# A change to a kernel

A Trainium2 kernel in raw Bass. Each change is traced through the code before it is run; then its result is given, and at the end why.

## The inputs

From the reference program:

~~~python
kernel_name = 'mk_conv_attn_hybrid_d2_conv_nchw256_r2_8558f2'
~~~

The reference program's inputs, by name, type and shape:

~~~text
x: float32 [8, 128, 32, 32]
L0_conv_dw_w: float32 [128, 1, 3, 3]
L0_conv_dw_b: float32 [128]
L0_conv_om_w: float32 [216, 128]
L0_conv_om_b: float32 [216]
L0_conv_vp_w: float32 [128, 128]
L0_conv_vp_b: float32 [128]
L0_conv_op_w: float32 [128, 128]
L1_attn_Wq: float32 [128, 256]
L1_attn_bq: float32 [256]
L1_attn_Wk: float32 [128, 256]
L1_attn_bk: float32 [256]
L1_attn_Wv: float32 [128, 128]
L1_attn_bv: float32 [128]
L1_attn_Wo: float32 [128, 128]
L1_attn_bo: float32 [128]
L1_attn_rel_bias: float32 [8, 65]
L1_attn_ln1_g: float32 [128]
L1_attn_ln1_b: float32 [128]
L1_attn_W_lin: float32 [128, 128]
L1_attn_b_lin: float32 [128]
L1_attn_ln2_g: float32 [128]
L1_attn_ln2_b: float32 [128]
L1_ffn_Wr: float32 [128, 8]
L1_ffn_br: float32 [8]
L1_ffn_ln_g: float32 [8, 128]
L1_ffn_ln_b: float32 [8, 128]
L1_ffn_W1: float32 [8, 128, 512]
L1_ffn_b1: float32 [8, 512]
L1_ffn_W2: float32 [8, 512, 128]
L1_ffn_b2: float32 [8, 128]
~~~

## The kernel

This version passes the check below. Parts that the changes do not touch are left out, as marked.

~~~python
from contextlib import ExitStack
import concourse.bass as bass
from concourse import mybir
ALU = mybir.AluOpType
ACT = mybir.ActivationFunctionType
AX = mybir.AxisListType
F32 = mybir.dt.float32
I32 = mybir.dt.int32
BF16 = mybir.dt.bfloat16
U32 = mybir.dt.uint32
P = 128
IMAGES, SIDE = 8, 32
PIX = SIDE * SIDE
TOK = IMAGES * PIX
CH = 512
HALF = SIDE // 2
NCH = TOK // CH
TPC = CH // P
GROUPS, CG, K = 8, 16, 9
GK = GROUPS * K
WIN5 = 25
PAD3, PAD5 = SIDE + 2, SIDE + 4
HEADS, DK, DV = 8, 32, 16
REACH = 32
QB = 32
QW = QB + 2 * REACH
UB = 4
EXPERTS, HID = 8, 512
HC = HID // P
NEG = -1e9
REGION = TOK + P
BLOCKS = 2 * TOK // P + EXPERTS
# ... lines 33 to 36 left out
NBX = 8
EPS = 1e-5
def sb(nc, st, name, shape, dt=F32):
    return st.enter_context(nc.sbuf_tensor(name, shape, dt))
def ps(nc, st, name, shape=(P, CH), dt=F32):
    return st.enter_context(nc.psum_tensor(name, list(shape), dt))
def sem(nc, st, name):
    return st.enter_context(nc.semaphore(name))
def front(nc, d, X, VP, OM, flag):
    with ExitStack() as st:
# ... lines 47 to 63 left out
        ahead = sb(nc, st, "f_ahead", [P, 1])
# ... lines 65 to 72 left out
        p_dw = [ps(nc, st, f"f_pdw{h}") for h in range(2)]
        p_stat = p_dw[0]
        p_val = [ps(nc, st, f"f_pval{h}") for h in range(2)]
        p_om = [ps(nc, st, f"f_pom{h}") for h in range(4)]
# ... lines 77 to 99 left out
        with nc.Block() as block:
# ... lines 101 to 115 left out
            def _(act):
                act.wait_ge(cleared, 4)
                act.activation(ahead[:], eps[:], ACT.Sqrt)
# ... lines 119 to 122 left out
                def image(n, j):
# ... lines 124 to 130 left out
                    for h in range(2):
                        act.wait_ge(val_done, n * 2 + h + 1)
                        act.activation(
                            VP[:, bass.ds(n, 1), 2 + h * HALF:2 + (h + 1) * HALF, 2:2 + SIDE]
                            .rearrange("p o a b -> p (o a) b"),
                            p_val[h][:].rearrange("p (a b) -> p a b", a=HALF),
# ... lines 137 to 139 left out
            def _(dve):
# ... lines 141 to 144 left out
                for n in range(IMAGES):
                    dve.wait_ge(x_in[n // 2], 32)
                    for h in range(2):
                        last = dve.bn_stats(stats[:, n, h, :], X[:, n * PIX + h * CH:n * PIX + (h + 1) * CH])
                    last.then_inc(folded, 1)
                for n in range(IMAGES):
                    dve.wait_ge(folded, n + 1)
                    last = dve.bn_aggr(mv[:, n, :], stats[:, n, :, :])
                last.then_inc(stat, 1)
# ... lines 154 to 167 left out
                def taps(n, j):
# ... lines 169 to 171 left out
                    for k in range(PT, K):
                        for h in range(2):
                            out = omin[j][:, h * CH:(h + 1) * CH].rearrange("p (a b) -> p a b", a=HALF)
                            src = xnp[j][:, k // 3 + h * HALF:k // 3 + (h + 1) * HALF, k % 3:k % 3 + SIDE]
                            if k == PT:
                                dve.wait_ge(dw_done, n * 2 + h + 1)
                                before = p_dw[h][:].rearrange("p (a b) -> p a b", a=HALF)
# ... lines 179 to 207 left out
            def _(pe):
# ... lines 209 to 217 left out
                def offsets(n, j):
                    if not isinstance(n, int) or n:
                        pe.wait_ge(om_out, n * 4)
                    for q in range(4):
                        pe.wait_ge(tap_done, n * TD + (TD - 1 + q // 2))
                        for t in range(2):
                            last = pe.matmul(p_om[q][:, t * 3 * GK:(t + 1) * 3 * GK],
                                             omin[j][:, (2 * q + t) * P:(2 * q + t + 1) * P], omT[:],
                                             start=True, stop=True)
                        last.then_inc(om_done, 1)
                def image(n, j):
                    pe.wait_ge(normed, n + 1)
                    if not isinstance(n, int) or n:
                        pe.wait_ge(val_out, n * 2)
                    for h in range(2):
                        pe.matmul(p_val[h][:], vpT[:],
                                  xnp[j][:, 1 + h * HALF:1 + (h + 1) * HALF, 1:1 + SIDE],
                                  start=True, stop=True).then_inc(val_done, 1)
                    for h in range(2):
                        if not isinstance(n, int) or n:
                            pe.wait_ge(tap_done, n * TD - TD + h + 1)
                        for k in range(PT):
                            last = pe.matmul(p_dw[h][:], diag[k][:],
                                             xnp[j][:, k // 3 + h * HALF:k // 3 + (h + 1) * HALF,
                                                    k % 3:k % 3 + SIDE],
                                             start=(k == 0), stop=(k == PT - 1))
                        last.then_inc(dw_done, 1)
                    if not isinstance(n, int) or n:
                        offsets(n - 1, 1 - j)
                images(pe, image)
                offsets(IMAGES - 1, 1)
                pe.wait_ge(stat, 6)
                pe.transpose(p_stat[0:1, 0:P], fone[:], ident[:]).then_inc(avg, 1)
def sample_fast(nc, d, X, VP, OM):
    ROWS = 3 * GROUPS * 5
    pool_taps = (1, 5, 8, 12, 15, 19, 22)
    dve_taps = [t for t in range(WIN5) if t not in pool_taps]
    TAPS = dict(a=dve_taps[1::2], b=dve_taps[0::2], c=pool_taps)
    kind = {t: k for k in TAPS for t in TAPS[k]}
    NA, NBT, NC = (len(TAPS[k]) for k in "abc")
    ND = NA + NBT
# ... lines 259 to 264 stand in the diff
        opT = sb(nc, st, "s_opT", [P, P])
        zero = sb(nc, st, "s_zero", [P, 1])
        MY = sb(nc, st, "s_MY", [P, 3, TPC, GK])
        PR = sb(nc, st, "s_PR", [P, 3, 3, TPC, GK])
        fac = sb(nc, st, "s_fac", [P, 2, 3, TPC, GK])
        rest = sb(nc, st, "s_rest", [P, TPC, 5, GROUPS * 5])
        parts = sb(nc, st, "s_parts", [P, TPC, 5, 3, GROUPS * 5], BF16)
        AT = [sb(nc, st, f"s_AT{j}", [ROWS, 5, CH], BF16) for j in range(2)]
        prod_a = [sb(nc, st, f"s_pa{i}", [P, CH]) for i in range(3)]
        prod_b = [sb(nc, st, f"s_pb{i}", [P, CH]) for i in range(3)]
# ... lines 275 to 286 stand in the diff
        cleared = sem(nc, st, "s_cleared")
        step = sem(nc, st, "s_step")
        sized = sem(nc, st, "s_sized")
        coef = sem(nc, st, "s_coef")
        high = sem(nc, st, "s_high")
        left = sem(nc, st, "s_left")
        mid = sem(nc, st, "s_mid")
        low = sem(nc, st, "s_low")
        turned = sem(nc, st, "s_turned")
        stored = sem(nc, st, "s_stored")
        bc = sem(nc, st, "s_bc")
        mul = sem(nc, st, "s_mul")
        widened = sem(nc, st, "s_widened")
        mul_c = sem(nc, st, "s_mul_c")
        summed = sem(nc, st, "s_summed")
        sum_a = sem(nc, st, "s_sum_a")
        sum_c = sem(nc, st, "s_sum_c")
        outp = sem(nc, st, "s_outp")
        resid = sem(nc, st, "s_resid")
        STEPS = 2
        def known(c):
            return isinstance(c, int)
        def chunks(eng, chunk):
            chunk(0, 0, 0)
            chunk(1, 1, 0)
            with eng.Fori(1, IMAGES - 1) as n:
                chunk(n * 2, 0, n)
                chunk(n * 2 + 1, 1, n)
            chunk(NCH - 2, 0, IMAGES - 1)
            chunk(NCH - 1, 1, IMAGES - 1)
        def window(n, h, t):
            y, x = t // 5, t % 5
            return VP[:, bass.ds(n, 1), h * HALF + y:h * HALF + y + HALF, x:x + SIDE] \
                .rearrange("p o a b -> p (o a) b")
        with nc.Block() as block:
            @block.sync
            def _(sp):
                sp.dma_start(prod_a[0][:, 0:P], d["c_ident"]).then_inc(w_in, 16)
                sp.dma_start(opT[:], d["op_wT"]).then_inc(w_in, 16)
                sp.dma_start(PR[0:ROWS].rearrange("p a b t k -> p (a b t k)")[:, 0:5 * P],
                             d["c_select"].rearrange("r b c -> r (b c)")).then_inc(w_in, 16)
            @block.gpsimd
            def _(pool):
                nc.gpsimd.memset(zero[:], 0.0).then_inc(zeroed, 1)
                def chunk(c, j, n):
                    for t in range(WIN5):
                        if kind[t] == "b" and t != TAPS["b"][0]:
                            b = TAPS["b"].index(t)
                            pool.wait_ge(mul, c * ND + dve_taps.index(t) + 1)
                            if b == 1:
                                if not known(c) or c >= 2:
# ... lines 338 to 344 left out
                        if kind[t] == "c":
                            i = TAPS["c"].index(t)
                            k = (j * NC + i) % 2
                            pool.wait_ge(widened, c * NC + i + 1)
                            if not known(c) or c * NC + i >= 2:
                                pool.wait_ge(sum_c, c * NC + i - 1)
                            nc.gpsimd.tensor_tensor(
                                prod_c[k][:].rearrange("p (a b) -> p a b", a=HALF),
                                wide[k][:].rearrange("p (a b) -> p a b", a=HALF),
                                window(n, j, t), ALU.mult).then_inc(mul_c, 1)
                chunks(pool, chunk)
            @block.scalar
            def _(act):
                act.wait_ge(w_in, 48)
                act.wait_ge(zeroed, 1)
                act.activation(ident[:], prod_a[0][:, 0:P], ACT.Copy)\
                   .then_inc(cast, 1)
                act.activation(sel[:].rearrange("p b c -> p (b c)"),
                               PR[0:ROWS].rearrange("p a b t k -> p (a b t k)")[:, 0:5 * P], ACT.Copy)\
                   .then_inc(cast, 1)
                def factors(c):
                    off = OM[:, bass.ds(c * TPC, TPC), 0:2 * GK].rearrange("p t (a k) -> p a t k", a=2)
                    if not known(c) or c:
                        act.wait_ge(step, c * STEPS)
                    act.activation(fac[:, :, 1], off, ACT.Abs).then_inc(sized, 1)
                    act.activation(fac[:, :, 0], off, ACT.Relu, scale=-1.0)
                    act.activation(fac[:, :, 2], off, ACT.Relu)
                    act.wait_ge(sized, c * 2 + 1)
                    act.activation(fac[:, :, 1], fac[:, :, 1], ACT.Copy, scale=-1.0, bias=1.0).then_inc(sized, 1)
                def take_high(c):
                    act.wait_ge(coef, c * 9 + 9)
                    if not known(c) or c:
                        act.wait_ge(turned, c * 3)
                    for t in range(TPC):
                        act.activation(parts[:, t, :, 0].rearrange("p q (g b) -> p q g b", b=5),
                                       A[:, t].rearrange("p g (q b) -> p q g b", b=5),
                                       ACT.Copy).then_inc(high, 1)
                def clear():
                    act.activation(p_A[:, 0:TPC * GROUPS * WIN5],
                                   zero[:].to_broadcast([P, TPC * GROUPS * WIN5]), ACT.Copy)\
                       .then_inc(cleared, 1)
                def take_mid(c):
                    act.wait_ge(left, c * TPC + TPC)
                    act.activation(parts[:, :, :, 1], rest[:], ACT.Copy).then_inc(mid, 1)
                    clear()
                def store_rows(c, j, r):
                    if r == 0 and (not known(c) or c >= 2):
# ... lines 392 to 398 stand in the diff
                        if ahead and t == 0:
                            take_high(c + 1)
                        if t == 2 and (not known(c) or c + 2 < NCH):
# ... lines 402 to 415 stand in the diff
                clear()
                take_high(0)
                take_mid(0)
                for r in range(3):
                    store_rows(0, 0, r)
                chunks(act, chunk)
            @block.vector
            def _(dve):
                WEIGHT_STEPS = 13
                def weights(c, k):
                    m = OM[:, bass.ds(c * TPC, TPC), 2 * GK:3 * GK]
                    b = c * STEPS
                    if k == 0:
                        dve.wait_ge(sized, c * 2 + 2)
                        dve.tensor_tensor(MY[:], fac[:, 0],
                                          m.rearrange("p (o t) k -> p o t k", o=1).to_broadcast([P, 3, TPC, GK]),
                                          ALU.mult).then_inc(step, 1)
                    elif k < 4:
                        if k == 1:
                            dve.wait_ge(step, b + 1)
                        q = k - 1
                        ins = dve.tensor_tensor(
                            PR[:, q].rearrange("p r t k -> p r (t k)"), MY[:].rearrange("p r t k -> p r (t k)"),
                            fac[:, 1, q].rearrange("p (o t) k -> p o (t k)", o=1).to_broadcast([P, 3, TPC * GK]),
                            ALU.mult)
                        if q == 2:
                            ins.then_inc(step, 1)
                    else:
                        i = k - 4
                        q, r = i // 3, i % 3
                        v = A.rearrange("p t g (a b) -> p (t g) a b", a=5)[:, :, r:r + 3, q:q + 3]
                        w = PR[:, q, r].rearrange("p t (g a b) -> p (t g) a b", a=3, b=3)
                        if i:
                            dve.wait_ge(coef, c * 9 + i)
                        else:
                            dve.wait_ge(step, b + 2)
                            dve.wait_ge(cleared, c + 1)
                        dve.tensor_tensor(v, v, w, ALU.add).then_inc(coef, 1)
                def split_rest(c):
                    dve.wait_ge(high, c * TPC + TPC)
                    for t in range(TPC):
                        dve.tensor_tensor(rest[:, t].rearrange("p q (g b) -> p q g b", b=5),
                                          A[:, t].rearrange("p g (q b) -> p q g b", b=5),
                                          parts[:, t, :, 0].rearrange("p q (g b) -> p q g b", b=5),
                                          ALU.subtract).then_inc(left, 1)
                def split_low(c):
                    dve.wait_ge(mid, c + 1)
                    dve.tensor_tensor(parts[:, :, :, 2], rest[:], parts[:, :, :, 1], ALU.subtract)\
                       .then_inc(low, 1)
                def multiply(c, n, h, t):
                    dve.wait_ge(bc, c * WIN5 + t + 1)
                    if kind[t] == "a":
                        a = TAPS["a"].index(t)
                        out = prod_a[a % 3]
                        if not known(c) or c * NA + a >= 3:
                            dve.wait_ge(sum_a, c * NA + a - 2)
                    else:
                        b = TAPS["b"].index(t)
                        out = prod_b[b % 3]
                        if b >= 3:
                            dve.wait_ge(summed, c * (NBT - 1) + max(b - 3, 1))
# ... lines 477 to 483 stand in the diff
                    cols = X[:, bass.ds(c * CH, CH)]
                    dve.tensor_tensor(cols, cols, p_out[j][:], ALU.add).then_inc(resid, 1)
                def chunk(c, j, n):
                    for t in range(WIN5):
                        if kind[t] != "c":
                            multiply(c, n, j, t)
                        if not known(c) or c + 1 < NCH:
                            if t == 1:
                                split_rest(c + 1)
                            if t == 5:
                                split_low(c + 1)
                        if (not known(c) or c + 2 < NCH) and 5 <= t < 5 + WEIGHT_STEPS:
                            weights(c + 2, t - 5)
                        if t == TAKE and (not known(c) or c):
                            residual(c - 1, 1 - j)
                dve.wait_ge(cast, 2)
                for k in range(WEIGHT_STEPS):
                    weights(0, k)
                split_rest(0)
                split_low(0)
                for k in range(WEIGHT_STEPS):
                    weights(1, k)
                chunks(dve, chunk)
                residual(NCH - 1, 1)
# ... lines 508 to 534 stand in the diff
                        a = TAPS["a"].index(t)
                        pe.wait_ge(mul, c * ND + dve_taps.index(t) + 1)
                        if a == 0 and (not known(c) or c >= 2):
                            pe.wait_ge(resid, c - 1)
                        pe.matmul(p_out[j][:], opT[:], prod_a[a % 3][:], start=(a == 0), stop=False)\
                          .then_inc(sum_a, 1)
                    else:
                        i = TAPS["c"].index(t)
                        pe.wait_ge(mul_c, c * NC + i + 1)
                        pe.matmul(p_out[j][:], opT[:], prod_c[(j * NC + i) % 2][:], start=False, stop=False)\
                          .then_inc(sum_c, 1)
                def close(c, j):
                    pe.wait_ge(summed, c * (NBT - 1) + (NBT - 1))
                    pe.matmul(p_out[j][:], opT[:], acc[j][:], start=False, stop=True).then_inc(outp, 1)
                def sums_due(c, j, t):
                    for k in "ac":
                        b = t - LAGS[k]
                        if b < 0 and kind[b + WIN5] == k and (not known(c) or c):
                            sum_up(c - 1, 1 - j, b + WIN5)
                        if 0 <= b < WIN5 and kind[b] == k:
                            sum_up(c, j, b)
                def chunk(c, j, n):
                    for t in range(WIN5):
                        spread(c, j, t)
                        sums_due(c, j, t)
                        if t in ROUNDS and (not known(c) or c + 1 < NCH):
                            turn(c + 1, ROUNDS.index(t))
                        if t == CLOSE and (not known(c) or c):
                            close(c - 1, 1 - j)
                for r in range(3):
                    turn(0, r)
                chunks(pe, chunk)
                for t in range(max(LAGS.values())):
                    for k in "ac":
                        b = t + WIN5 - LAGS[k]
                        if b < WIN5 and kind[b] == k:
                            sum_up(NCH - 1, 1, b)
                close(NCH - 1, 1)
def sample_general(nc, d, X, VP, OM, flag):
    TPI = PIX // P
    with ExitStack() as st:
# ... lines 576 to 584 left out
        AGT = sb(nc, st, "g_AGT", [P, TPI, P])
# ... lines 586 to 589 left out
        p_tr = [ps(nc, st, f"g_ptr{i}") for i in range(2)]
        p_s = ps(nc, st, "g_ps", (P, P))
        p_st = ps(nc, st, "g_pst", (P, P))
        p_o = ps(nc, st, "g_po", (P, P))
# ... lines 594 to 610 left out
        with nc.Block() as block:
# ... lines 612 to 675 left out
            def _(act):
                far = act.value_load(flag[0:1, 0:1])
                with act.If(far > 0):
                    with act.Fori(0, IMAGES) as n:
                        for h in range(2):
                            act.wait_ge(vturn, n + 1)
                            act.activation(VT[:, h * 4:h * 4 + 4].rearrange("p m c -> p (m c)"), p_tr[h][:],
                                           ACT.Copy).then_inc(vout, 1)
                        with act.Fori(0, TPI) as t:
# ... lines 685 to 691 left out
                            with act.Fori(0, GROUPS) as g:
                                cg = c * GROUPS + g
                                act.wait_ge(applied, cg)
                                for h in range(2):
                                    act.wait_ge(turned, cg * 2 + h + 1)
                                    act.activation(AGT[:, h * 4:h * 4 + 4].rearrange("p m c -> p (m c)"),
                                                   p_tr[h][:], ACT.Copy).then_inc(moved, 1)
                act.nop()
            @block.tensor
            def _(pe):
                far = pe.value_load(flag[0:1, 0:1])
                with pe.If(far > 0):
                    pe.wait_ge(w_in, 16 * (IMAGES + 5))
                    with pe.Fori(0, IMAGES) as n:
                        pe.wait_ge(image, n + 1)
                        pe.wait_ge(moved, n * (TPI * (2 + 2 * GROUPS)))
                        for m in range(TPI):
                            last = pe.transpose(p_tr[m // 4][:, (m % 4) * P:(m % 4 + 1) * P],
                                                VC[:, m * P:(m + 1) * P], ident[:])
                        last.then_inc(vturn, 1)
                        with pe.Fori(0, TPI) as t:
                            c = n * TPI + t
                            with pe.Fori(0, GROUPS) as g:
# ... lines 715 to 718 left out
                                for m in range(TPI):
                                    last = pe.transpose(p_tr[m // 4][:, (m % 4) * P:(m % 4 + 1) * P],
                                                        AG[:, m * P:(m + 1) * P], ident[:])
                                    if m % 4 == 3:
                                        last.then_inc(turned, 1)
                                pe.wait_ge(moved, c * (2 + 2 * GROUPS) + 2 + 2 * g + 2)
                                for m in range(TPI):
                                    last = pe.matmul(p_s[:, bass.ds(g * CG, CG)], AGT[:, m, :],
                                                     VT[:, m, bass.ds(g * CG, CG)],
                                                     start=(m == 0), stop=(m == TPI - 1))
                                last.then_inc(applied, 1)
# ... lines 730 to 743 left out
def within(c):
    return not isinstance(c, int) or 0 <= c < NCH
# ... lines 746 to 753 left out
def token_norm(nc, d, X, XA, const):
    LAGS = 1
    with ExitStack() as st:
        center, ones, eps = const.center, const.ones, const.eps
        sq = [sb(nc, st, f"n_sq{k}", [P, CH]) for k in range(4)]
        p_c = [ps(nc, st, f"n_pc{k}") for k in range(4)]
        p_v = [ps(nc, st, f"n_pv{k}") for k in range(4)]
# ... lines 761 to 767 left out
        with nc.Block() as block:
# ... lines 769 to 778 left out
            def _(pe):
                pe.wait_ge(w_in, 48)
                def step(s, k, h):
# ... lines 782 to 785 left out
                    if within(s):
                        if some(s, 4):
                            pe.wait_ge(written, s - 3)
                        pe.matmul(p_c[k][:], center[:], X[:, bass.ds(s * CH, CH)], start=True, stop=True)\
                          .then_inc(centered, 1)
                skewed(pe, NCH, LAGS, step, 4, 4)
            @block.scalar
            def _(act):
# ... lines 794 to 807 left out
                skewed(act, NCH, LAGS, step, 4, 4)
            @block.vector
            def _(dve):
                with dve.Fori(0, NCH // 4) as i:
                    for k in range(4):
                        c = i * 4 + k
                        dve.wait_ge(inverted, c * 2 + 2)
                        off = REACH + (k % 2) * CH
                        dve.tensor_tensor(XA[:, bass.ds(i * 2 + k // 2, 1), off:off + CH]
                                          .rearrange("p o w -> p (o w)"), p_c[k][:], sq[k][:],
                                          ALU.mult).then_inc(written, 1)
def attention(nc, d, XA, const):
    PADA = PIX + 2 * REACH
    VW = DV + 1
    NU = TOK // (UB * QB)
    NS = 2 * IMAGES
    US = NU // NS
    NB = US * UB
    NT = HEADS
    NPM = 1
    ROWS = CH + 2 * REACH
    with ExitStack() as st:
# ... lines 830 to 839 left out
        XS = [sb(nc, st, f"a_XS{j}", [P, ROWS]) for j in range(2)]
        Q = [sb(nc, st, f"a_Q{j}", [P, 2, CH]) for j in range(2)]
        KT = [sb(nc, st, f"a_KT{j}", [P, 2, PADA]) for j in range(2)]
        V = [sb(nc, st, f"a_V{j}", [QW, NB, HEADS, VW]) for j in range(2)]
        E = [sb(nc, st, f"a_E{b}", [P, NT, QW]) for b in range(2)]
# ... lines 845 to 848 left out
        OT = [sb(nc, st, f"a_OT{j}", [P, CH]) for j in range(2)]
        p_s = ps(nc, st, "a_ps", (P, 4, CH))
        p_t = ps(nc, st, "a_pt", (P, 2, NT // 2, P))
        p_m = [ps(nc, st, f"a_pm{k}") for k in range(NPM)]
        p_o = ps(nc, st, "a_po")
        toeplitz = nc.dram_tensor("toeplitz", [QB, 4, 2, QW], F32, kind="Internal").ap()
# ... lines 855 to 877 left out
        def plan(s):
            known = isinstance(s, int)
            ahead, keys, out = not known or s + 1 < NS, not known or s + 2 < NS, not known or s > 0
            return ([(0, "q", m, s + 1) for m in range(2)] * ahead + [(1, "k", m, s + 2) for m in range(2)] * keys
                    + [(2, "v", m, s + 1) for m in range(2)] * ahead + [(2, "o", 0, s - 1)] * out
                    + [(3, "v", m, s + 1) for m in range(2, 4)] * ahead)
# ... lines 884 to 890 left out
        def numbered(s, unit=None):
# ... lines 892 to 896 left out
            elif isinstance(s, int) and s == 0:
# ... lines 898 to 903 left out
            for i, item in enumerate(items):
                bank = (n0 + i) % NPM if isinstance(n0, int) else (FIRST + i) % NPM
                here = [x[1] for x in items[:i]]
                at = len(before) + i - NPM
                need = None
                if at >= 0:
                    q = kinds[at] == "q"
                    tail = kinds[at + 1:len(before) + i]
                    back = tail.count("q") if q else len(tail) - tail.count("q")
                    now = (a0 + here.count("q")) if q else (d0 + len(here) - here.count("q"))
                    need = (act_took if q else dve_took, now - back)
# ... lines 915 to 925 left out
        with nc.Block() as block:
# ... lines 927 to 960 left out
            def _(pe):
                pe.wait_ge(w_in, 16 * NW)
                pe.wait_ge(cleared, 6)
                def product(item, number, bank, need, img=None):
                    _, kind, m, s = item
# ... lines 966 to 968 left out
                    if kind in "qk":
                        w = wq if kind == "q" else wk
                        n, h = (img[kind] if img else (s // 2, s % 2))
                        src = XA[:, bass.ds(n, 1), REACH + h * CH:REACH + (h + 1) * CH] \
                            .rearrange("p o w -> p (o w)")
                        last = pe.matmul(out[:], w[:, m, :], src, start=True, stop=True)
                    elif kind == "v":
                        pe.wait_ge(staged, s + 1)
                        j = img["ring"] if img else s % 2
                        for b in range(UB):
                            at = (m * UB + b) * QB
                            last = pe.matmul(out[0:QW, b * P:(b + 1) * P], XS[j][:, at:at + QW], wv[:],
                                             start=True, stop=True)
                    else:
                        pe.wait_ge(ostored, (s + 1) * US)
                        j = (img["ring"] if img else s % 2)
                        last = pe.matmul(out[:], wo[:], OT[j][:], start=True, stop=True)
                    last.then_inc(made, 1)
                def scores(t, place, u, lead):
                    j, kj, hf = place % 2, (place // 2) % 2, place % 2
# ... lines 989 to 994 left out
                    for hh in range(2):
                        for c in range(UB):
                            for r in range(4):
                                rows, blk = slice(r * DK, (r + 1) * DK), u * UB + c
                                at = hf * CH + blk * QB
                                last = pe.matmul(p_s[c * QB:(c + 1) * QB, r, hh * QW:(hh + 1) * QW],
                                                 Q[j][rows, hh, blk * QB:(blk + 1) * QB],
                                                 KT[kj][rows, hh, at:at + QW], start=True, stop=True)
                    last.then_inc(scored, 1)
                def turn(t, u):
                    for b in range(2):
                        for k in range(NT // 2):
# ... lines 1007 to 1010 left out
                            last = pe.transpose(p_t[0:QW, b, k, :], E[u % 2][:, o, :], ident[:])
                        last.then_inc(turned, 1)
                def mix(t, place, u):
                    j = place % 2
# ... lines 1015 to 1019 left out
                    for o in range(HEADS):
                        for c in range(UB):
                            hh, r = o // 4, o % 4
                            last = pe.matmul(p_o[c * QB:(c + 1) * QB, o * VW:(o + 1) * VW],
                                             PT[u % 2][:, r * 2 + hh, c * QB:(c + 1) * QB],
                                             V[j][:, u * UB + c, o, :], start=True, stop=True)
                    last.then_inc(mixed, 1)
# ... lines 1027 to 1035 left out
                def body(s, place, n=None):
                    loop = n is not None
                    known = isinstance(s, int)
                    if loop:
                        img = dict(q=(n + (place % 2), (place + 1) % 2), k=(n + 1, place % 2))
                    for u in range(US):
                        t = s * US + u
                        if not known or t + 1 < NU:
                            nxt = (u + 1) // US
                            lead = None
                            if nxt:
                                _, dn, an = start(s)
                                lead = (an + 2, dn + (2 if not known or s + 2 < NS else 0))
                            scores(t + 1, (place + nxt) % 4, (u + 1) % US, lead)
                        if not known or t >= 2:
                            turn_out(t - 2, u)
                        due = numbered(s, u)
                        def make(x):
                            if loop:
                                product(*x, img=dict(img, ring=(place + 1) % 2))
# ... lines 1056 to 1059 left out
                        turn(t, u)
                        for x in due[1:2]:
                            make(x)
                        if not known or t >= 1:
                            if u == 1:
                                pe.wait_ge(dve_took, start(s)[1])
                            mix(t - 1, place if u else (place - 1) % 4, (u - 1) % US)
# ... lines 1067 to 1075 left out
            def _(act):
# ... lines 1077 to 1088 left out
                def copy_pt(t, u):
# ... lines 1090 to 1092 left out
                    act.activation(PT[u % 2][:, NT // 2:, :], p_t[0:QW, 1], ACT.Copy).then_inc(pt_act, 1)
                def copy_out(t, place, u):
                    act.wait_ge(oturned, t + 1)
                    act.activation(OT[place % 2][:, u * P:(u + 1) * P],
                                   p_o[:, HEADS * VW:HEADS * VW + P], ACT.Copy).then_inc(ostored, 1)
# ... lines 1098 to 1101 left out
                def body(s, place, n=None):
                    known = isinstance(s, int)
                    for u in range(US):
                        t = s * US + u
                        if not known or t >= 2:
                            copy_out(t - 2, place if u >= 2 else (place - 1) % 4, (u - 2) % US)
                        for x in numbered(s, u):
                            if x[0][1] == "q":
                                take(*x, (place + 1) % 2)
                        if not known or t + 1 < NU:
# ... lines 1112 to 1117 left out
            def _(dve):
                dve.wait_ge(w_in, 16 * NW)
                dve.wait_ge(cleared, 6)
                def stage(s, ring, n, h):
                    dve.tensor_copy(XS[ring][:], XA[:, bass.ds(n, 1), h * CH:h * CH + ROWS]
                                    .rearrange("p o w -> p (o w)")).then_inc(staged, 1)
                def take(item, number, bank, need, ring, kj, kh, n, h):
                    _, kind, m, s = item
                    dve.wait_ge(made, number + 1)
                    if kind == "k":
                        at = REACH + kh * CH
                        dve.tensor_scalar(KT[kj][:, m, at:at + CH], p_m[bank][:], bk[:, m:m + 1], None,
                                          ALU.add).then_inc(dve_took, 1)
                    elif kind == "v":
# ... lines 1132 to 1135 left out
                    else:
                        cols = XA[:, bass.ds(n, 1), REACH + h * CH:REACH + (h + 1) * CH] \
# ... lines 1138 to 1140 left out
                def soft(t, place, u):
                    which = 0 if (place % 2, u) == (0, 0) else 2 if (place % 2, u) == (1, US - 1) else 1
# ... lines 1143 to 1175 left out
                def body(s, place, n=None):
                    known = isinstance(s, int)
                    n_ = s // 2 if known else n
                    for u in range(US):
                        t = s * US + u
                        if not known or t + 1 < NU:
                            soft(t + 1, (place + (u + 1) // US) % 4, (u + 1) % US)
                        for x in numbered(s, u):
                            if x[0][1] != "q":
                                take(*x, (place + 1) % 2, (place // 2 + 1) % 2, place % 2,
                                     n_ if place % 2 else n_ - 1, (place + 1) % 2)
                        copy_pt(t, u)
                        if not known or t >= 1:
                            scale(t - 1, u - 1)
                        if u == US - 1 and (not known or s + 2 < NS):
                            stage(s + 2, place % 2, n_ + 1, place % 2)
# ... lines 1192 to 1195 left out
def feed_forward(nc, d, X, XA, const):
    LAGS = 4
    with ExitStack() as st:
# ... lines 1199 to 1203 left out
        sq1 = [sb(nc, st, f"l_sq1{k}", [P, CH]) for k in range(2)]
        sq2 = [sb(nc, st, f"l_sq2{k}", [P, CH]) for k in range(2)]
        xs = [sb(nc, st, f"l_xs{k}", [P, CH]) for k in range(2)]
        y = [sb(nc, st, f"l_y{k}", [P, CH]) for k in range(2)]
        z = [sb(nc, st, f"l_z{k}", [P, CH]) for k in range(2)]
        p_c1 = [ps(nc, st, f"l_pc1{k}") for k in range(2)]
        p_c2 = [ps(nc, st, f"l_pc2{k}") for k in range(2)]
        p_v1 = ps(nc, st, "l_pv1")
        p_v2 = ps(nc, st, "l_pv2")
        p_l = ps(nc, st, "l_pl")
# ... lines 1214 to 1222 left out
        with nc.Block() as block:
# ... lines 1224 to 1228 left out
            def _(pe):
# ... lines 1230 to 1232 left out
                def step(s, k, h):
# ... lines 1234 to 1259 left out
                    if within(c):
                        if some(c, 2):
                            pe.wait_ge(scaled[0], c - 1)
                        pe.matmul(p_c1[k][:], center[:],
                                  XA[:, bass.ds(h, 1), REACH + k * CH:REACH + (k + 1) * CH]
                                  .rearrange("p o w -> p (o w)"), start=True, stop=True)\
                          .then_inc(centered[0], 1)
                skewed(pe, NCH, LAGS, step, 2, LAGS + 2)
            @block.scalar
            def _(act):
# ... lines 1270 to 1298 left out
                skewed(act, NCH, LAGS, step, 2, LAGS + 2)
            @block.vector
            def _(dve):
# ... lines 1302 to 1304 left out
                def step(s, k, h):
                    c = s - 4
                    if within(c):
# ... lines 1308 to 1311 left out
                        cols = X[:, bass.ds(c * CH, CH)]
# ... lines 1313 to 1325 left out
                skewed(dve, NCH, LAGS, step, 2, LAGS + 2)
def dispatch(nc, d, X, const, ew, table, slots):
    NT = 2 * TPC
    GRP = IMAGES
    NR = 23
    with ExitStack() as st:
# ... lines 1332 to 1344 left out
        spread = [sb(nc, st, f"m_spread{h}", [P, 2, NT]) for h in range(2)]
# ... lines 1346 to 1361 left out
        at = sb(nc, st, "m_at", [P, NT, EXPERTS])
# ... lines 1363 to 1372 left out
        p_t = [[ps(nc, st, f"m_pt{h}{q}") for q in range(2)] for h in range(2)]
        p_r = [ps(nc, st, f"m_pr{h}") for h in range(2)]
        p_b = ps(nc, st, "m_pb")
# ... lines 1376 to 1401 left out
        with nc.Block() as block:
# ... lines 1403 to 1447 left out
            def _(pe):
                def front(g):
# ... lines 1450 to 1452 left out
                    for q in range(2):
                        for t in range(TPC):
                            last = pe.transpose(p_t[h][q][:, t * P:(t + 1) * P], tile(g, q * TPC + t), ident[:])
                        last.then_inc(turned, 1)
# ... lines 1457 to 1460 left out
                    for t in range(NT):
                        last = pe.matmul(p_r[h][:, t * EXPERTS:(t + 1) * EXPERTS], tile(g, t), wrc[:],
                                         start=True, stop=True)
                    last.then_inc(judged, 1)
# ... lines 1465 to 1479 left out
                for e in range(EXPERTS):
                    for q in range(HC):
                        last = pe.matmul(p_b[:, e * HC + q:e * HC + q + 1], ew.w1[:, e, q * P:(q + 1) * P],
                                         ew.lnb[:, e:e + 1], start=True, stop=True)
                last.then_inc(counted, 1)
            @block.scalar
            def _(act):
                act.preload_act_table_set("natural_log_exp_and_others")
                act.wait_ge(cleared, 6)
                for g in range(GRP):
                    h = g % 2
                    act.wait_ge(noted, g * 3 + 3)
                    act.activation(inv[h][:], spread[h][:], ACT.Ln).then_inc(logged, 1)
# ... lines 1493 to 1507 left out
            def _(dve):
# ... lines 1509 to 1511 left out
                def note(g):
# ... lines 1513 to 1523 left out
                    dve.tensor_scalar(spread[h][:, 0], mv[h][:, :, 1], EPS, None, ALU.add)
                    dve.tensor_scalar(spread[h][:, 1], mv[h][:, :, 1], 1.0 + EPS, EPS * EPS, ALU.mult, ALU.add)\
# ... lines 1526 to 1556 left out
                def place_rows(g):
# ... lines 1558 to 1574 left out
                    dve.tensor_tensor(at[:], src[:], cnt[:, 1], ALU.subtract).then_inc(route, 1)
                    dve.tensor_tensor(base_row[:], total[:], region[:], ALU.add).then_inc(route, 1)
                    dve.wait_ge(route, r + 16)
                    dve.tensor_tensor(at[:], at[:], base_row[:].rearrange("p (o e) -> p o e", o=1)
# ... lines 1579 to 1581 left out
                    dve.tensor_tensor(at[:], at[:], cnt[:, 0], ALU.add).then_inc(route, 1)
                    for c in range(2):
                        dve.wait_ge(route, r + 19 + 2 * c)
                        dve.tensor_tensor(wpos[:], at[:], hot[:, c], ALU.mult).then_inc(route, 1)
# ... lines 1586 to 1648 left out
def experts(nc, const, ew, table, slots, picks):
    with ExitStack() as st:
# ... lines 1651 to 1657 left out
        p_x = [ps(nc, st, f"e_px{j}") for j in range(2)]
        p_h = [ps(nc, st, f"e_ph{j}") for j in range(2)]
        p_y = [ps(nc, st, f"e_py{j}") for j in range(2)]
# ... lines 1661 to 1672 left out
        with nc.Block() as block:
# ... lines 1674 to 1702 left out
            def _(pe):
# ... lines 1704 to 1706 left out
                def first(b, j):
                    pe.wait_ge(x_out, b + 1)
                    pe.wait_ge(w_out, b + 1)
                    for q in range(HC):
                        last = pe.matmul(p_h[j % 2][:, q * P:(q + 1) * P], w1s[j % 2][:, q, :], xT[j % 2][:],
                                         start=True, stop=True)
                    last.then_inc(up, 1)
                def second(b, j):
# ... lines 1715 to 1718 left out
                    for q in range(HC):
                        last = pe.matmul(p_y[j % 2][:, 0:P], hT[j % 2][:, q, :],
                                         w2[:, bass.ds(e, 1), q * P:(q + 1) * P].rearrange("p o h -> p (o h)"),
                                         start=(q == 0), stop=(q == HC - 1))
                    last.then_inc(down, 1)
                def step(s, j, i, lo=0, hi=BLOCKS):
                    if hi:
                        turn_x(s, j, i)
                    for back, stage in ((1, first), (2, second)):
                        if back >= lo and (not isinstance(s, int) or 0 <= s - back < BLOCKS):
                            stage(s - back, (j - back) % NBX)
# ... lines 1730 to 1737 left out
            def _(act):
                def scale_out(b, j):
                    act.wait_ge(biased, b + 1)
                    act.activation(yw[j][:], yb[j][:], ACT.Copy, scale=rows[j][:, P + 1:P + 2])\
# ... lines 1742 to 1762 left out
            def _(dve):
# ... lines 1764 to 1777 left out
                def step(s, j):
                    for back, stage in ((0, copy_x), (0, copy_w), (2, add_bias)):
                        if not isinstance(s, int) or 0 <= s - back < BLOCKS:
                            stage(s - back, (j - back) % NBX)
# ... lines 1782 to 1788 left out
def combine(nc, const, ew, X, picks, out):
    NB = 3
    with ExitStack() as st:
        y = [[sb(nc, st, f"c_y{c}{j}", [P, TPC, P]) for j in range(NB)] for c in range(2)]
        o = [sb(nc, st, f"c_o{j}", [P, CH]) for j in range(NB)]
        p_t = [ps(nc, st, f"c_pt{j}") for j in range(NB)]
        y_in, stored, base = ew.loaded[:NB], ew.loaded[NB:2 * NB], 16 * (BLOCKS // NBX)
# ... lines 1796 to 1798 left out
        with nc.Block() as block:
            @block.sync
            def _(sp):
                for c in range(NCH):
                    j = c % NB
                    if c >= NB:
                        sp.wait_ge(turned, c - NB + 1)
                    for k in range(2):
                        src = picks[k * TOK + c * CH:k * TOK + (c + 1) * CH, :]
                        sp.dma_start(y[k][j][:], src.rearrange("(t p) c -> p t c", p=P)).then_inc(y_in[j], 16)
            @block.vector
            def _(dve):
                for c in range(NCH + 1):
                    if c < NCH:
                        j = c % NB
                        dve.wait_ge(y_in[j], base + 32 * (c // NB + 1))
                        dve.tensor_tensor(y[0][j][:], y[0][j][:], y[1][j][:], ALU.add).then_inc(both, 1)
                    if c:
                        b = c - 1
                        dve.wait_ge(turned, b + 1)
                        if b >= NB:
                            dve.wait_ge(stored[b % NB], base + 16 * (b // NB))
                        dve.tensor_tensor(o[b % NB][:], p_t[b % NB][:], X[:, b * CH:(b + 1) * CH], ALU.add)\
                           .then_inc(added, 1)
            @block.tensor
            def _(pe):
                for c in range(NCH):
                    j = c % NB
                    pe.wait_ge(both, c + 1)
                    if c >= NB:
                        pe.wait_ge(added, c - NB + 1)
                    for t in range(TPC):
                        last = pe.transpose(p_t[j][:, t * P:(t + 1) * P], y[0][j][:, t, :], const.ident[:])
                    last.then_inc(turned, 1)
            @block.scalar
            def _(act):
                for c in range(NCH):
                    act.wait_ge(added, c + 1)
                    act.dma_start(out[c // 2, :, (c % 2) * CH:(c % 2 + 1) * CH], o[c % NB][:])\
                       .then_inc(stored[c % NB], 16)
                for j in range(NB):
                    act.wait_ge(stored[j], base + 16 * len(range(j, NCH, NB)))
def program(nc, d, out, dbg=None):
    with ExitStack() as st:
        X = sb(nc, st, "X", [P, TOK])
# ... lines 1844 to 1853 left out
        with ExitStack() as st1:
# ... lines 1855 to 1860 left out
            slots = nc.dram_tensor("slots", [SLOTS, ROW], F32, kind="Internal").ap()
            picks = nc.dram_tensor("picks", [2 * TOK + PADS * P, P], F32, kind="Internal").ap()
# ... lines 1863 to 1868 left out
def arrays_of(inp):
# ... lines 1870 to 1885 left out
    sel = np.zeros((3, GROUPS, 5, 5, P), np.float32)
    for g_ in range(GROUPS):
        for b in range(5):
            sel[:, g_, b, b, g_ * CG:(g_ + 1) * CG] = 1
    n["c_select"] = sel.reshape(3 * GROUPS * 5, 5, P)
# ... lines 1891 to 1912 left out
    n["c_dest"] = (np.arange(TOK, dtype=np.int32).reshape(NCH // 2, 2 * TPC, P).transpose(2, 0, 1)[:, :, None]
# ... lines 1914 to 1925 left out
def kernel(**inputs):
# ... lines 1927 to 1931 left out
    d = {k: nc.dram_tensor("in_" + k, list(a.shape), mybir.dt.from_np(a.dtype), kind="ExternalInput").ap()
         for k, a in arrays.items()}
    out = nc.dram_tensor("out", [IMAGES, P, PIX], F32, kind="ExternalOutput").ap()
# ... lines 1935 to 1937 left out
~~~

## The check

Each version is built for the chip and then run in the instruction-level simulator with its race detector on. The run must end, and the outputs must be finite and agree with the reference within bounds. A version can fail by a data race, a semaphore race, a deadlock, NaN or inf, wrong values, a read of memory that it has not written, or a refusal by the build. The simulator fills memory that was never written with NaN and refuses most reads of bytes that still belong to an earlier tile.

## Change 1, to the kernel above

~~~diff
--- before.py
+++ after.py
@@ -259,6 +259,7 @@
     LAGS = dict(a=4, c=7)
     CLOSE, TAKE = 11, 14
     ROUNDS = (8, 12, 16)
+    STORES = (10, 14, 18)
     with ExitStack() as st:
         ident = sb(nc, st, "s_ident", [P, P], BF16)
         sel = sb(nc, st, "s_sel", [ROWS, 5, P], BF16)
@@ -275,12 +276,15 @@
         prod_c = [sb(nc, st, f"s_pc{i}", [P, CH]) for i in range(2)]
         wide = [sb(nc, st, f"s_wide{i}", [P, CH]) for i in range(2)]
         acc = [sb(nc, st, f"s_acc{j}", [P, CH]) for j in range(2)]
-        NB = 3
+        NB = 4
+        ORDER = [x for u in range(WIN5) for x in [("spread", u)] + ([("turn", ROUNDS.index(u))] if u in ROUNDS else [])]
+        bank_of = {x: i % NB for i, x in enumerate(ORDER)}
         p_A = ps(nc, st, "s_A", (P, 2 * CH))
         A = p_A[:, 0:TPC * GROUPS * WIN5].rearrange("p (t g w) -> p t g w", t=TPC, g=GROUPS)
         p_bc = [ps(nc, st, f"s_pbc{i}") for i in range(NB)]
         p_out = [ps(nc, st, f"s_pout{j}") for j in range(2)]
-        p_tr = ps(nc, st, "s_ptr", (P, 2, CH), BF16)
+        def turns(r):
+            return p_bc[bank_of["turn", r]][:].bitcast(BF16).rearrange("p (q w) -> p q w", q=2)
         w_in = sem(nc, st, "s_w_in")
         zeroed = sem(nc, st, "s_zeroed")
         cast = sem(nc, st, "s_cast")
@@ -392,7 +396,7 @@
                         act.wait_ge(bc, (c - 1) * WIN5)
                     act.wait_ge(turned, c * 3 + r + 1)
                     q, w = 2 * r, min(2, 5 - 2 * r)
-                    act.activation(AT[j][:, q:q + w], p_tr[0:ROWS, 0:w], ACT.Copy).then_inc(stored, 1)
+                    act.activation(AT[j][:, q:q + w], turns(r)[0:ROWS, 0:w], ACT.Copy).then_inc(stored, 1)
                 def chunk(c, j, n):
                     for t in range(WIN5):
                         ahead = not known(c) or c + 1 < NCH
@@ -402,14 +406,14 @@
                             factors(c + 2)
                         if ahead and t == 5:
                             take_mid(c + 1)
-                        if ahead and t in (13, 16, 20):
-                            store_rows(c + 1, 1 - j, (13, 16, 20).index(t))
+                        if ahead and t in STORES:
+                            store_rows(c + 1, 1 - j, STORES.index(t))
                         if kind[t] == "c":
                             i = TAPS["c"].index(t)
                             act.wait_ge(bc, c * WIN5 + t + 1)
                             if not known(c) or c * NC + i >= 2:
                                 act.wait_ge(mul_c, c * NC + i - 1)
-                            act.activation(wide[(j * NC + i) % 2][:], p_bc[t % NB][:], ACT.Copy)\
+                            act.activation(wide[(j * NC + i) % 2][:], p_bc[bank_of["spread", t]][:], ACT.Copy)\
                                .then_inc(widened, 1)
                 factors(0)
                 factors(1)
@@ -477,7 +481,7 @@
                         elif not known(c) or c:
                             dve.wait_ge(summed, c * (NBT - 1) + b - 2)
                     dve.tensor_tensor(out[:].rearrange("p (a b) -> p a b", a=HALF),
-                                      p_bc[t % NB][:].rearrange("p (a b) -> p a b", a=HALF),
+                                      p_bc[bank_of["spread", t]][:].rearrange("p (a b) -> p a b", a=HALF),
                                       window(n, h, t), ALU.mult).then_inc(mul, 1)
                 def residual(c, j):
                     dve.wait_ge(outp, c + 1)
@@ -508,27 +512,37 @@
             @block.tensor
             def _(pe):
                 pe.wait_ge(cast, 2)
+                def free(c, place):
+                    at, chunk = place - NB, c
+                    if at < 0:
+                        at, chunk = at + len(ORDER), c - 1
+                        if known(c) and chunk < 0:
+                            return
+                    kind_, b = ORDER[at]
+                    if kind_ == "turn":
+                        if known(c) and chunk + 1 >= NCH:
+                            free(chunk, at)
+                        else:
+                            pe.wait_ge(stored, (chunk + 1) * 3 + b + 1)
+                    elif kind[b] == "c":
+                        pe.wait_ge(widened, chunk * NC + TAPS["c"].index(b) + 1)
+                    else:
+                        pe.wait_ge(mul, chunk * ND + dve_taps.index(b) + 1)
                 def turn(c, r):
                     if r == 0:
                         pe.wait_ge(low, c + 1)
-                    if not known(c) or c * 3 + r:
-                        pe.wait_ge(stored, c * 3 + r)
+                    if not known(c) or c:
+                        free(c - 1, ORDER.index(("turn", r)))
                     for q in range(2 * r, min(2 * r + 2, 5)):
                         for t in range(TPC):
-                            last = pe.transpose(p_tr[0:ROWS, q % 2, t * P:(t + 1) * P],
+                            last = pe.transpose(turns(r)[0:ROWS, q % 2, t * P:(t + 1) * P],
                                                 parts[:, t, q].rearrange("p a b -> p (a b)"), ident[:])
                     last.then_inc(turned, 1)
                 def spread(c, j, t):
                     if t % 10 == 0:
-                        pe.wait_ge(stored, c * 3 + t // 10 + 1)
-                    b = t - NB if t >= NB else max(u for u in range(WIN5) if u % NB == t)
-                    back = 0 if t >= NB else 1
-                    if not known(c) or c >= back:
-                        if kind[b] == "c":
-                            pe.wait_ge(widened, c * NC + (TAPS["c"].index(b) + 1 - back * NC))
-                        else:
-                            pe.wait_ge(mul, c * ND + (dve_taps.index(b) + 1 - back * ND))
-                    pe.matmul(p_bc[t % NB][:], sel[:, t % 5, :], AT[j][:, t // 5, :],
+                        pe.wait_ge(stored, 3 if known(c) and c == 0 else c * 3 + t // 10 + 1)
+                    free(c, ORDER.index(("spread", t)))
+                    pe.matmul(p_bc[bank_of["spread", t]][:], sel[:, t % 5, :], AT[j][:, t // 5, :],
                               start=True, stop=True).then_inc(bc, 1)
                 def sum_up(c, j, t):
                     if kind[t] == "a":
~~~

### Trace

1. The diff, hunk by hunk.
- Hunk 1 adds `STORES = (10, 14, 18)`.
- Hunk 2 sets `NB = 4`, adds `ORDER` and `bank_of`, drops the bf16 tensor `p_tr`, and makes `turns(r)` a bf16 view of one `p_bc` bank.
- Hunk 3 makes `store_rows` read `turns(r)`.
- Hunk 4 moves the ACT stores from t = 13, 16, 20 to 10, 14, 18, and `widened` copies read `p_bc[bank_of["spread", t]]`.
- Hunk 5 does the same for the DVE multiply.
- Hunk 6 adds `free(c, place)` on PE. It replaces the bank waits in `turn` and `spread`, drops the `stored` wait of `turn`, and makes every t % 10 == 0 wait of chunk 0 ask for `stored` >= 3.

2. PSUM space. `p_A` is 2*512 fp32 = 4 KiB, 2 banks. `p_bc` takes 4 and `p_out` 2, so 8 of 8. Before, it was 2 + 3 + 2 + 1 (`p_tr`: 2*512*2 B = 2 KiB). It fits exactly.

3. Places in `ORDER`: spreads 0..8 sit at 0..8, turn0 at 9, spreads 9..12 at 10..13, turn1 at 14, spreads 13..16 at 15..18, turn2 at 19, and spreads 17..24 at 20..27. That is 28 places, and 28 % 4 = 0, so a place minus 4 is the previous user of the bank across the chunk edge too. The turns land in banks 1, 2 and 3. PE's `chunk` issues spread(t), then sums, then turn if t is in `ROUNDS` (8, 12, 16), which is the same order.

4. Is the view legal? A bank of [128, 512] fp32 becomes [128, 1024] bf16, split into q=2, w=512. The slice `[0:ROWS, q % 2, t*P:(t+1)*P]` is 120 partitions by 128 bf16, with start offsets 256 B apart. The Trainium skill's PSUM page says a 2-byte transpose writes slots in pairs as one word and each element is right at unit step with even, 4-byte aligned runs, which is the case here. The output dtype equals the input dtype. For r=2 only q=4 is written, and w = 1 is read. The ACT read of bf16 from PSUM is aligned. Whether `.bitcast` accepts this operand is not decided by a printed line, but the sizes divide.

5. Accumulation bits. Each spread is a single `start=True, stop=True` matmul over the full bank, and a 2-byte transpose never accumulates. No accumulation group lives in a `p_bc` bank, so the cleared bits cost nothing. The `p_out` groups have their own banks.

6. Does every bank reuse wait for its real reader? The kinds are c at 1, 5, 8, 12, 15, 19, 22. Chunk c, middle trip:
- turn0 (9) follows place 5, spread 5, kind c: `widened` >= 7c+2. Right.
- spread 11 (12) follows spread 8: `widened` 7c+3.
- spread 12 (13) follows turn0: `stored` >= (c+1)*3+1, exactly store r=0 of c+1.
- turn1 (14) follows spread 9: `mul` >= 18c+7, since `dve_taps` begins 0, 2, 3, 4, 6, 7, 9. Right.
- spread 16 (18) follows turn1: `stored` 3(c+1)+2.
- turn2 (19) follows spread 13 at place 15, `mul`.
- spread 20 (23) follows turn2: `stored` 3(c+1)+3.
- spreads 0..3 of the next chunk follow places 24..27, spreads 21..24 of chunk c, with `chunk = c - 1`. Each has one reader, counted in engine order.

7. Does `turn(c + 1, r)` use the right chunk? It calls `free(c - 1, ...)` on its own c, so the running chunk. For chunk 0's prologue there is no wait, and the three turns use three untouched banks.

8. First chunk. Spread 0 at bank 0 has no predecessor. Spreads 1, 2, 3 overwrite turn banks 1, 2, 3 of the prologue, and `free` returns at `chunk < 0`. Could ACT still be reading? `3 if known(c) and c == 0` makes spread 0 wait for all three stores, and later PE work is behind it. For chunk 1 onward the turn banks were released at places 13, 18, 23 of the chunk before, so a weaker 3c+1 at t=0 is enough there.

9. Last chunk. c=15 has no turns. Spread 12 meets kind "turn" with chunk+1 = 16 >= 16 and recurses to `free(15, 9)`, place 5: `widened` for tap 5. Spread 16 recurses to place 10 (spread 9), and spread 20 to place 15 (spread 13). Those are the true last users. Chunks 14 and 15 are known, and the loop n = 1..6 covers 2..13, where c+1 < 16 always; no symbolic comparison is reached.

10. Do the new waits close a cycle? Spread 12 waits for ACT's t=10 slot. ACT reaches it after `widened` for tap 8 (needs bc of spread 8 and `mul_c` of i=0) and then needs turn0, issued at PE t=8. Turn0 needs `low` for c+1 from DVE t=5, which needs `mid` from ACT t=5, which needs `left` from DVE t=1. All are before PE t=12.
Spread 16 needs ACT t=14: past tap 12, whose spread is issued and whose `mul_c` is i=1. Pool's i=1 needs only the previous chunk's i=6 sum, at PE t=4. Turn1 is at PE t=12.
Spread 20 needs ACT t=18: past tap 15, needing `mul_c` i=2, which needs `sum_c` i=0 at PE t=8. Turn2 at t=16 needs `mul` of tap 13.

11. Other PE waits in that path. `close(c-1)` at t=11 waits for Pool's sums of chunk c-1, whose multiplies are done. DVE's `residual` at t=14 waits for that close, and nothing PE waits on before t=14 sits behind it. Spread 18 waits `widened` of tap 15, and ACT gets there after its t=14 store, fed by turn1. Spread 23 waits for tap 19: `mul_c` i=3, which needs `sum_c` i=1 at PE t=12. Spread 1 of the next chunk needs tap 22: `mul_c` i=4, `sum_c` i=2, PE t=15. No cycle shows.

12. Earlier stores and AT. `store_rows(c+1, 1-j, 0)` writes the AT buffer last read in chunk c-1 and waits `bc` >= 25c, all of those spreads; moving to t=10 keeps that. Readers wait 3c+1, 3c+2, 3c+3 before q = 0, 2, 4. `parts` is rewritten by `take_high` only after `turned` covers all three turns. The dropped `stored` wait in `turn` guarded only `p_tr`, which is gone.

13. Bank collisions. ACT may read turn0's bank while PE writes turn1's: banks 1 and 2, distinct. DVE and ACT spread reads are in banks that PE re-enters only after step 6's waits. Pool never touches PSUM.

14. Forecast: no fault found. The riskiest access is spreads 1 to 3 of chunk 0 over the prologue's turn banks, closed by the `stored` >= 3 wait; next is spread 12 over turn0, closed by `pe.wait_ge(stored, (chunk + 1) * 3 + b + 1)`. The remaining doubt is the bf16 view of an fp32 bank. A pass is expected.

Verdict before the run: it passes the check (chance of passing: 90 in 100).

### Result

The version passed the check. It also gave the right result on a Trainium2 chip.

## Why change 1 passed

A near version deadlocked:

~~~text
DeadlockException: Deadlock detected!
simulate(): machine quiescent with 40 timeline(s) still parked — deadlock:
  core 0 I-1276: parked on SemWait { wait: SyncWait { sync_type: semaphore, id: 132, ant_name: Some("s_bc"), wait_mode: sem_ge_imm, wait_value: Some(13), wait_reg: None }, receive_overhead_ns: 4 }
  core 0 I-1713: parked on SemWait { wait: SyncWait { sync_type: semaphore, id: 132, ant_name: Some("s_bc"), wait_mode: sem_ge_imm, wait_value: Some(14), wait_reg: None }, receive_overhead_ns: 11 }
[cut]
~~~

From that version to this one:

~~~diff
--- before.py
+++ after.py
@@ -260,4 +260,5 @@
     CLOSE, TAKE = 11, 14
     ROUNDS = (8, 12, 16)
+    STORES = (10, 14, 18)
     with ExitStack() as st:
         ident = sb(nc, st, "s_ident", [P, P], BF16)
@@ -406,6 +407,6 @@
                         if ahead and t == 5:
                             take_mid(c + 1)
-                        if ahead and t in (13, 16, 20):
-                            store_rows(c + 1, 1 - j, (13, 16, 20).index(t))
+                        if ahead and t in STORES:
+                            store_rows(c + 1, 1 - j, STORES.index(t))
                         if kind[t] == "c":
                             i = TAPS["c"].index(t)
~~~

The place most easily broken is the bank shared by `turn` 0 and spread 12. With `NB = 4`, `ORDER` puts turn 0 at place 9 and spread 12 at place 13, both bank 1. So `free` makes spread 12 of chunk 0 wait for `stored` >= 4, the first store of chunk 1.

ACT issues that store in its own tap loop. `STORES = (10, 14, 18)` places it at t=10, ahead of tap 12, whose copy waits `bc` >= 13. Turn 0 is issued at PE t=8, so PE needs nothing from spread 12 to feed the store. The store runs, spread 12 is released, and ACT's tap 12 follows.

The near version stored at t=13. ACT then stopped at tap 12 on `bc` >= 13, while PE's spread 12 waited for the store behind it. The message shows `s_bc` parked at 13, likely ACT, and at 14, likely DVE at tap 13. It names neither engine and the excerpt shows no PE wait, but the differing lines and both numbers fit.

The deciding rule comes from the code: a store that frees a bank must precede, on ACT, any wait for the spread that reuses it. The old second and third places, 16 and 20, do not form this cycle by the same count: of the spreads, ACT taps 15 and 19 need none past 15 and 19, and their `mul_c` waits come from earlier taps (not run separately).

The trace in hindsight. The forecast was right. Step 10 decided it: "Spread 12 waits for ACT's t=10 slot", with taps 5 and 8 ahead and tap 12 behind. Step 10 is false in "Pool's i=1 needs only the previous chunk's i=6 sum": the code also waits `widened` >= 7c+2, and Pool's b-tap waits on `mul` precede it. Both come from earlier taps, so no cycle results. The Pool parts of steps 10, 11 and 13 rest partly on left-out lines 338 to 344. The result settles step 4's doubt: `.bitcast` builds, and the view gives right values on the chip.

To carry over. When a PSUM bank is newly shared between two uses, find the engine instruction that frees it and check that, in that engine's program order, it comes before every wait for the matmul that reuses the bank.
